# A change to a kernel

A Trainium2 kernel in raw Bass. Each change is traced through the code before it is run; then its result is given, and at the end why.

## The inputs

From the reference program:

~~~python
kernel_name = 'mk_metaformer_d1_conv_nchw256_r2_3d605d'
~~~

The reference program's inputs, by name, type and shape:

~~~text
x: float32 [16, 128, 32, 32]
L0_conv_m1_Win: float32 [2048, 1024]
L0_conv_m1_convw: float32 [1024, 1, 4]
L0_conv_m1_convb: float32 [1024]
L0_conv_m1_Wx: float32 [68, 1024]
L0_conv_m1_Wdt: float32 [1024, 64]
L0_conv_m1_bdt: float32 [1024]
L0_conv_m1_Alog: float32 [1024, 2]
L0_conv_m1_D: float32 [1024]
L0_conv_m1_Wout: float32 [1024, 1024]
L0_conv_m2_Win: float32 [2048, 1024]
L0_conv_m2_convw: float32 [1024, 1, 4]
L0_conv_m2_convb: float32 [1024]
L0_conv_m2_Wx: float32 [68, 1024]
L0_conv_m2_Wdt: float32 [1024, 64]
L0_conv_m2_bdt: float32 [1024]
L0_conv_m2_Alog: float32 [1024, 2]
L0_conv_m2_D: float32 [1024]
L0_conv_m2_Wout: float32 [1024, 1024]
L0_conv_ln1_g: float32 [1024]
L0_conv_ln1_b: float32 [1024]
L0_conv_ln2_g: float32 [1024]
L0_conv_ln2_b: float32 [1024]
L0_conv_W_mid: float32 [128, 128]
L0_conv_W_spa: float32 [1024, 1024]
L0_conv_b_spa: float32 [1024]
L0_conv_W_res: float32 [128, 128]
L0_ffn_W_gat: float32 [128, 16]
L0_ffn_att_src: float32 [4, 4]
L0_ffn_att_dst: float32 [4, 4]
L0_ffn_b_gat: float32 [16]
L0_ffn_ln_gamma: float32 [16]
L0_ffn_ln_beta: float32 [16]
L0_ffn_W1: float32 [4, 128, 256]
L0_ffn_b1: float32 [4, 256]
L0_ffn_W2: float32 [4, 256, 128]
L0_ffn_b2: float32 [4, 128]
L0_ffn_edge_index: int32 [2, 524288]
~~~

## The kernel

This version passes the check below. Parts that the changes do not touch are left out, as marked.

~~~python
from contextlib import ExitStack
import concourse.bass as bass
from concourse import mybir
ALU = mybir.AluOpType
ACT = mybir.ActivationFunctionType
AX = mybir.AxisListType
F32 = mybir.dt.float32
BF16 = mybir.dt.bfloat16
I32 = mybir.dt.int32
P = 128
LOG_P = 7
B, C, S = 16, 128, 1024
NT = B * C
KC = S // P
DTR, NST, DCONV = 64, 2, 4
XD = DTR + 2 * NST
QW = 512
NQ = NT // QW
HALF = S // QW
# ... lines 20 to 23 left out
HEADS, EXP = 4, 4
H16 = HEADS * EXP
# ... lines 26 to 40 left out
ROW = H16 + 2 * HEADS
TR = 256
SUMS = HEADS * (EXP + 1)
class Chain:
    def __init__(self, eng, sem, base=0):
        self.eng, self.sem, self.base, self.n = eng, sem, base, 0
    def mark(self, ins):
        self.n += 1
        ins.then_inc(self.sem, 1)
        return self.n
    def wait(self, mark):
        self.eng.wait_ge(self.sem, self.base + mark)
    def __call__(self, ins, wait_apart=None):
        self.n += 1
        ins.then_inc(self.sem, 1)
        if wait_apart:
            wait_apart(self.eng, (self.sem, self.base + self.n))
        else:
            self.eng.wait_ge(self.sem, self.base + self.n)
    def end(self, per):
        assert self.n == per, (self.n, per)
# ... lines 62 to 91 left out
WIN, WOUT = 3, 4
PAIRS = 16
NQ_ALL = B * S // QW
SLOTS = 7
# ... lines 96 to 99 left out
def sort_places(plan):
    stages, groups = {}, {}
    tick, turn, last = 0, 0, None
    def place(n):
        return (n // PRE_TICKS - B, n % PRE_TICKS) if n < B * PRE_TICKS else divmod(n - B * PRE_TICKS, TICKS)
    for n, (kind, _, _) in enumerate(plan):
        if kind == TURN:
            t, q = last
            first = PACKETS * (t + 1) + TURN_LAG[min(q, TICKS - 1)]
            for g in range(KF // QW):
                groups[divmod(first + g, PACKETS)] = (turn, g)
            turn += 1
            tick = B * PRE_TICKS + TICKS * (t + 2) + (1 if q >= TICKS - 1 else 0)
        elif kind == FLIP:
            stages.setdefault(last, []).append(n)
        else:
            last = place(tick)
            stages.setdefault(last, []).append(n)
            tick += 1
    return stages, groups
def unit_chunks(t, y):
    s, d = divmod(t - OUT_AT, KC)
    at = UNITS * d + UNITS // 3 * y
    return [4 * KC * s + u for u in range(at, at + UNITS // 3) if u < 4 * KC and 0 <= s < NI]
# ... lines 124 to 132 stand in the diff
            return (where or ctx).enter_context(nc.psum_tensor(name, shape, dt))
        sorted_d, first_d, len_d, sums_d, r_d, sz_d, xt_d, v_d, tab_d = (
            scr[k] for k in ("sorted", "first", "len", "sums", "r", "sz", "xt", "v", "tab"))
        s_passed = sem("s_passed")
        def wait_apart(eng, *waits):
            for sem_, n in waits:
                eng.wait_ge(sem_, n)
            eng.sem_inc(s_passed, 1)
        ident = sb("ident", [P, P], F32)
        eps5 = sb("eps5", [P, 1], F32)
        eps6 = sb("eps6", [P, 1], F32)
# ... lines 144 to 147 left out
        x_in = a["x"].rearrange("b c h w -> b c (h w)")
        plan = sort_plan()
        stages, groups = sort_places(plan)
        turns = [n for n, step in enumerate(plan) if step[0] == TURN]
        done_at = [0]
        for kind, _, _ in plan:
            done_at.append(done_at[-1] + {UP: 4, BOTH: 4, FLIP: 2, TURN: 0}[kind])
        def keys_in(n):
            return sum(1 for kind, _, _ in plan[:n] if kind != FLIP) % 2
        def half_done(n, half):
            kind, s, _ = plan[n - 1]
            return done_at[n - 1] + (done_at[n] - done_at[n - 1]) // 2 * (half + 1) if s == LOG_F - 1 else done_at[n]
        with ExitStack() as st, nc.Block() as block:
            w = [{k: a[f"m{m}_{k}"] for k in ("WinT", "convw", "convb", "WxT", "WdtT", "bdt", "Alog", "D", "WoutT")}
# ... lines 162 to 165 left out
            w_in = sb("w_in", [P, WIN, KC, P], F32, st)
            w_out = sb("w_out", [P, WOUT, S], F32, st)
# ... lines 168 to 172 left out
            area = sb("area", [P, 5, S], F32, st)
# ... lines 174 to 187 left out
            stats = sb("stats", [P, HALF, 6], F32, st)
# ... lines 189 to 203 left out
            in_ps = ps("in_ps", [P, 2, QW], F32, st)
            dt_ps = ps("dt_ps", [P, QW], F32, st)
            turn_ps = ps("turn_ps", [P, QW], F32, st)
            out_ps = ps("out_ps", [P, 4, QW], F32, st)
            relu, soft, dec0, dec1, dtu = ([temps[:, i, x, :] for x in range(2)] for i in range(5))
            w_res = bc[:, 0, 0:P]
            b_spa = temps[0:1, 0].rearrange("p x n -> p (x n)")
            w_spa = act[:, 0:2].rearrange("p x k n -> p (x k n)").rearrange("p (k n) -> p k n", n=S)
            xin = [area[:, n, :] for n in (0, 1)]
            r1 = area[:, 2, :]
            r2 = [area[:, n, :] for n in (3, 4)]
            ln_g, ln_b, sn = (area[:, n, :] for n in range(3))
            xo = [area[:, n, :] for n in (3, 4)]
            raw = [act[:, 2].rearrange("p k n -> p (k n)").bitcast(I32),
# ... lines 218 to 278 stand in the diff
                return per * s + (1 if jj == 0 else 1 + 2 * NST + jj) if b is None else per * s + (2 + b if b >= 0 else 0)
            def layer(s):
                return s // NQ
            ends = [image_end(n) for n in range(2 * B)]
            firsts_at = {(e, (1, 2, 4, 2)[n % 4]): n for n, e in enumerate(ends)}
            roots_at = {(e + (n % 4 == 2), (1, 2, 0, 2)[n % 4]): n for n, e in enumerate(ends)}
            seconds_at = {(e + (n % 4 > 0), (3, 0, 2, 0)[n % 4]): n for n, e in enumerate(ends)}
            mids_at = {(e + 1 + (n % 4 == 2), (3, 6, 3, 6)[n % 4]): n for n, e in enumerate(ends[:B])}
            outs_at = {e + 1 + (n % 4 == 2): n for n, e in enumerate(ends)}
            rests_at = {e - (n % 4 != 2): n for n, e in enumerate(ends) if n >= B}
            search = KC * (NI - 1) + KC + 2
# ... lines 290 to 296 left out
            @block.sync
            def _(sp):
                def load_in(n):
                    if n < 2 * NJ:
                        j, z = divmod(n, 2)
                        if n >= WIN:
                            was_j, was_z = divmod(n - WIN, 2)
                            sp.wait_ge((s_mx, s_mz)[was_z], was_j + 1)
                        at = (j % KC) * P + z * S
                        sp.dma_start(w_in[:, n % WIN], w[layer(j // KC)]["WinT"].rearrange("(k p) n -> p k n", p=P)
                                     [:, :, at:at + P]).then_inc(s_win[n % WIN], 16)
                def load_out(c):
                    if c < KC * 2 * B:
                        if c >= WOUT:
                            sp.wait_ge(s_oc, c - WOUT + 1)
                        k = c % KC
                        sp.dma_start(w_out[:, c % WOUT], w[c // (KC * B)]["WoutT"][k * P:(k + 1) * P, :])\
                            .then_inc(s_wout[c % WOUT], 16)
                def load_dt(j):
                    if 0 <= j < NJ:
                        if j >= 2:
                            sp.wait_ge(s_dtm, dt_use(j - 2) + 1)
                        at = (j % KC) * P
                        sp.dma_start(w_dt[:, j % 2], w[layer(j // KC)]["WdtT"][:, at:at + P]).then_inc(s_wdt[j % 2], 16)
                def load_x(m):
                    sp.dma_start(w_x[:], w[m]["WxT"].rearrange("(k p) n -> p k n", p=P)).then_inc(s_wx, 16)
                def load_ln(m):
                    for to, name in ((ln_g, "g"), (ln_b, "b")):
                        sp.dma_start(to, a[f"ln{m + 1}_{name}"].rearrange("(o n) -> o n", o=1).partition_broadcast(P)
                                     .rearrange("p o n -> p (o n)")).then_inc(s_gb, 16)
                def load_xt(s):
                    sp.dma_start(xT[:, s % 2], xt_d[s]).then_inc(s_xt[s % 2], 16)
                def load_image(b):
                    if b < B:
                        if b >= 2:
                            sp.wait_ge(s_pt, b - 1)
                        sp.dma_start(xin[b % 2], x_in[b]).then_inc(s_px[b % 2], 16)
                load_image(0)
                load_image(1)
                for n in range(2):
                    sp.dma_start(raw[n], a["edges"][n].rearrange("(p c) -> p c", p=P)).then_inc(s_edges, 16)
                sp.dma_start(w_spa, a["w_spaT"].rearrange("(k p) n -> p k n", p=P)).then_inc(s_pw, 16)
                sp.dma_start(b_spa, a["b_spa"].rearrange("(o n) -> o n", o=1)).then_inc(s_pw, 16)
                sp.dma_start(w_res, a["w_resT"]).then_inc(s_pw, 16)
                sp.dma_start(w_mid[:], a["w_midT"]).then_inc(s_pw, 16)
                load_x(0)
                for m in range(2):
                    with nc.allow_non_contiguous_dma(reason="small parameters, one to a partition"):
                        for to, of in ((conv_w[:, m], w[m]["convw"].rearrange("(k p) o t -> p k (o t)", p=P)),
# ... lines 346 to 349 left out
                            sp.dma_start(to, of).then_inc(s_small, 16)
# ... lines 351 to 356 left out
                for b in range(B):
                    load_image(b + 2)
                    if b % 4 == 3:
                        sp.wait_ge(s_xs, b + 1)
                        sp.dma_start(xt_d[b // 4], xT[:, b // 4 % 2]).then_inc(s_xst[b // 4 % 2], 16)
                    if b:
                        sp.wait_ge(s_r2, b)
                        sp.dma_start(r_d[b - 1], r2[(b - 1) % 2]).then_inc(s_rst[(b - 1) % 2], 16)
                for x in range(2):
                    sp.wait_ge(s_xst[x], 32)
                    sp.wait_ge(s_pa, B)
                    load_xt(x)
                sp.wait_ge(s_r2, B)
                sp.dma_start(r_d[B - 1], r2[(B - 1) % 2]).then_inc(s_rst[(B - 1) % 2], 16)
                for x in range(2):
                    sp.wait_ge(s_rst[x], 16 * B // 2)
                load_ln(0)
                sorted_out = False
                for t in range(STEPS):
# ... lines 376 to 379 left out
                    if 1 <= t <= NJ:
                        j = t - 1
                        sp.wait_ge(s_ez, j + 1)
                        sp.dma_start(sz_d[j], zst[:, j % 2, :]).then_inc(s_zs[j % 2], 16)
# ... lines 384 to 386 left out
                    if 0 <= j < NJ:
                        if j >= 2:
                            sp.wait_ge(s_y, j - 1)
                        sp.wait_ge(s_zs[j % 2], 16 * (j // 2 + 1))
                        sp.dma_start(gz[:, j % 2, :], sz_d[j]).then_inc(s_gz[j % 2], 16)
                    if t % KC == 0 and 2 <= t // KC + 1 < NQ:
                        s = t // KC + 1
                        sp.wait_ge(s_mz, KC * (s - 1))
                        load_xt(s)
                    if t % KC == 2 and NQ <= t // KC + 1 < NI:
                        s = t // KC + 1
                        sp.wait_ge(s_mz, KC * (s - 1))
                        for x in range(2):
                            sp.wait_ge(s_xos[x], 16 * 2 * (s - NQ + 1))
                        load_xt(s)
                    if t == KC * NQ + 1:
                        sp.wait_ge(s_dtm, dt_use(KC * (NQ - 1), -1) + 1)
                        load_x(1)
                    n = outs_at.get(t - 1)
                    if n is not None and n < B:
                        sp.wait_ge(s_xo, n + 1)
                        sp.dma_start(xt_d[NQ + n // 4].rearrange("p k (i c) -> p i k c", i=4)[:, n % 4],
                                     xo[n % 2].rearrange("p (k c) -> p k c", k=KC)).then_inc(s_xos[n % 2], 16)
                        if n == B - 1:
                            sp.wait_ge(s_sn, B)
                            load_ln(1)
                    elif n is not None:
                        sp.wait_ge(s_v, n - B + 1)
                        sp.dma_start(v_d[n - B], xo[n % 2]).then_inc(s_vst[n % 2], 16)
                    n = rests_at.get(t)
                    if n is not None:
                        i = n - B
                        if i >= 2:
                            sp.wait_ge(s_vst[n % 2], 16 * (i // 2))
                        else:
                            sp.wait_ge(s_xos[n % 2], 16 * B // 2)
                        sp.dma_start(xo[n % 2], r_d[i]).then_inc(s_rx[n % 2], 16)
# ... lines 424 to 426 left out
                    if t == search - 1:
                        sp.wait_ge(s_const, 3)
                        sp.dma_start(sorted_d[NE:NE + P, :].rearrange("(o c) x -> o (c x)", o=1),
                                     pad).then_inc(s_stored, 16)
                        sp.wait_ge(s_cmp, done_at[-1])
                        last = keys[keys_in(len(plan))]
                        sp.dma_start(sorted_d[0:NE, :].rearrange("(p c) o -> p (c o)", p=P),
                                     last[:].bitcast(I32)).then_inc(s_stored, 16)
                        with nc.allow_non_contiguous_dma(reason="one key of a row"):
                            sp.dma_start(first_d[:, :], last[:, 0:1]).then_inc(s_first, 16)
                        sp.wait_ge(s_first, 16)
                        sp.wait_ge(s_mz, NJ)
                        sp.dma_start(firsts, first_d[:, :].rearrange("p o -> o p").partition_broadcast(P)
                                     .rearrange("p o n -> p (o n)")).then_inc(s_first, 16)
                    if t == search + 3:
                        sp.wait_ge(s_len, 1)
                        with nc.allow_non_contiguous_dma(reason="one length of a row"):
                            sp.dma_start(len_d[:, :], len_f[:]).then_inc(s_lend, 16)
# ... lines 445 to 450 left out
            def _(g):
                g.memset(ident[:], 0.0).then_inc(s_const, 1)
                g.memset(eps5[:], 1e-5)
                g.memset(eps6[:], 1e-6)
                for x in range(2):
                    g.memset(padded[x][:], 0.0)
                g.iota(part_i[:], pattern=[[0, 1]], base=0, channel_multiplier=1)
                g.wait_ge(s_const, 1)
                g.affine_select(out=ident[:], in_=ident[:], compare_op=ALU.not_equal, fill=1.0, base=0,
                                pattern=[[-1, P]], channel_multiplier=1).then_inc(s_const, 1)
                g.wait_ge(s_mz, NJ)
                g.memset(pad, NO_KEY).then_inc(s_const, 1)
                g.wait_ge(s_rowi, 1)
                g.wait_ge(s_stored, 32)
                for x in range(2):
                    g.indirect_dma_start(row_of[x].bitcast(I32), None,
                                         sorted_d[0:NE, :].rearrange("(r c) o -> r (c o)", c=KF),
                                         bass.IndirectOffsetOnAxis(ap=row_i[:, x:x + 1], axis=0)).then_inc(s_rows, 16)
                g.wait_ge(s_rows, 32)
            @block.tensor
            def _(t_):
                def turn(place):
                    if place in groups:
                        n, g = groups[place]
                        old = keys[keys_in(turns[n])]
                        t_.wait_ge(s_cmp, half_done(turns[n], g // (GB // 2)))
                        t_.wait_ge(s_tev, n * GB + g)
                        for k in range(QW // P):
                            last = t_.transpose(turn_ps[:, k * P:(k + 1) * P],
                                                old[:, g * QW + k * P:g * QW + (k + 1) * P], ident[:])
                        last.then_inc(s_turn, 1)
# ... lines 482 to 601 left out
            def _(s_):
# ... lines 603 to 610 left out
                def normalise(b):
                    if b < B:
                        s_.wait_ge(s_pd, 2 * b + 1)
                        s_.activation(dev8[:], mv8[:, :, 1], ACT.Sqrt, bias=eps6[:, 0:1]).then_inc(s_pn, 1)
                        s_.wait_ge(s_pd, 2 * b + 2)
                        if b % 4 == 0 and b >= 2 * 4:
                            s_.wait_ge(s_xst[b // 4 % 2], 16 * (b // 8))
                        if b == 4:
                            s_.wait_ge(s_keys, 1)
                        if b >= 8:
                            s_.wait_ge(s_pm, b - 7)
                        for k in range(KC):
                            last = s_.activation(xT[:, b // 4 % 2, k, (b % 4) * P:(b % 4 + 1) * P],
                                                 out_ps[:, k // 4, (k % 4) * P:(k % 4 + 1) * P], ACT.Identity,
                                                 bias=shift8[:, k:k + 1], scale=rstd8[:, k:k + 1])
                        last.then_inc(s_xs, 1)
                def evacuate(j):
# ... lines 628 to 636 left out
                    s_.activation(act[:, s % 3, jj, :], src, ACT.Identity, bias=conv_b[:, m, jj:jj + 1],
                                  scale=conv_w[:, m, jj, 3:4]).then_inc(s_ex, 1)
# ... lines 639 to 646 left out
                def softplus(j):
                    x, m, jj = j % 2, layer(j // KC), j % KC
                    bias = dt_b[:, m, jj:jj + 1]
# ... lines 650 to 748 left out
            def _(v):
                ck = Chain(v, s_ck)
                kc, ks, kl, kb = (Chain(v, x) for x in (s_pck, s_cch, s_lch, s_bch))
                def statistics(b):
                    if b < B:
                        v.wait_ge(s_pt, b + 1)
                        for k in range(KC):
                            op = v.bn_stats(stats8[:, k, :], out_ps[:, k // 4, (k % 4) * P:(k % 4 + 1) * P])
                        kc(op)
                        v.wait_ge(s_xs, b)
                        for k in range(KC):
                            op = v.bn_aggr(mv8[:, k, :], stats8[:, k, :])
                        op.then_inc(s_pd, 1)
                        v.wait_ge(s_pd, 2 * b + 1)
                        v.wait_ge(s_pn, b + 1)
                        kc(v.reciprocal(rstd8[:], dev8[:]))
                        v.scalar_tensor_tensor(out=shift8[:], in0=mv8[:, :, 0], scalar=-1.0, in1=rstd8[:],
                                               op0=ALU.mult, op1=ALU.mult).then_inc(s_pd, 1)
# ... lines 767 to 773 left out
                def sort_stage(n):
                    kind, s, b = plan[n]
                    x = keys_in(n)
                    for half in range(2):
# ... lines 778 to 785 left out
                        else:
                            part = keys[x][:, half * KF // 2:(half + 1) * KF // 2]
                            v.tensor_scalar(part, part, sign[:, b:b + 1], None, ALU.mult).then_inc(s_cmp, 1)
# ... lines 789 to 791 left out
                def conv(j):
                    if j < NJ:
                        x, s, jj = j % 2, j // KC, j % KC
                        acc = act[:, s % 3, jj, :].rearrange("p (b n) -> p b n", n=P)
                        v.wait_ge(s_ex, j + 1)
                        for tap in (2, 1, 0):
# ... lines 798 to 802 left out
                            else:
                                op.then_inc(s_cv, 1)
                def step_size(j):
                    if 0 <= j < NJ:
                        v.wait_ge(s_soft, j + 1)
                        v.tensor_tensor(soft[j % 2], soft[j % 2], relu[j % 2], ALU.add).then_inc(s_dt, 1)
                def scan(j):
                    if 0 <= j < NJ:
# ... lines 811 to 813 left out
                        v.wait_ge(s_dt, j + 1)
                        v.wait_ge(s_u, j + 1)
                        kb(v.tensor_tensor(dtu[x], soft[x], u, ALU.mult))
                        v.wait_ge(s_dte, dt_use(KC * s, 2 * NST - 1) + 1)
                        kb(v.tensor_tensor(h0, dtu[x], bc[:, 0, :], ALU.mult))
                        v.wait_ge(s_dec, j + 1)
# ... lines 820 to 837 left out
                        v.wait_ge(s_gz[x], 16 * (j // 2 + 1))
                        v.tensor_tensor(u, h0, gz[:, x, :], ALU.mult).then_inc(s_y, 1)
                def norm_first(n):
                    v.wait_ge(s_oc, KC * (n + 1))
# ... lines 842 to 844 left out
                    v.bn_aggr(mv[:, n % 2, :], stats[:].rearrange("p h n -> p (h n)")).then_inc(s_ln1, 1)
                    v.wait_ge(s_ln1, n + 1)
                def norm_second(n):
                    v.wait_ge(s_dev, n + 1)
                    kl(v.reciprocal(rstd[:], dev[:, n % 2, :]))
                    if n < B:
                        v.wait_ge(s_mid, n)
                    v.tensor_scalar(sn, out_ps[:, 2 * (n % 2):2 * (n % 2) + 2].rearrange("p h n -> p (h n)"),
                                    mv[:, n % 2, 0:1], rstd[:, 0:1], ALU.subtract, ALU.mult).then_inc(s_ls, 1)
                    v.wait_ge(s_ls, n + 1)
                    v.wait_ge(s_gb, 32 * (n // B + 1))
                    kl(v.tensor_tensor(sn, sn, ln_g, ALU.mult))
                    v.tensor_tensor(sn, sn, ln_b, ALU.add).then_inc(s_sn, 1)
                    v.wait_ge(s_sn, n + 1)
                    if n >= B:
                        v.wait_ge(s_rx[n % 2], 16 * ((n - B) // 2 + 1))
                        v.tensor_tensor(xo[n % 2], xo[n % 2], sn, ALU.add).then_inc(s_rs, 1)
                        v.wait_ge(s_rs, n - B + 1)
# ... lines 863 to 884 left out
                v.wait_ge(s_edges, 32)
# ... lines 886 to 895 left out
                v.tensor_scalar(first, dst_i.bitcast(F32), NO_KEY_F, None, ALU.min).then_inc(s_keys, 1)
                v.wait_ge(s_keys, 1)
# ... lines 898 to 902 left out
                v.wait_ge(s_small, 160)
                v.wait_ge(s_rate, 2)
                bounds = bin_key[:].bitcast(F32)
                for t in range(STEPS):
# ... lines 907 to 917 left out
                    if t == search:
                        v.wait_ge(s_first, 32)
# ... lines 920 to 922 left out
                        ck(v.tensor_reduce(n_rows[:], before, AX.X, ALU.add))
                        ck(v.tensor_scalar(row_f[:], n_rows[:], -1.0, 0.0, ALU.add, ALU.max))
                        v.tensor_copy(row_i[:], row_f[:]).then_inc(s_rowi, 1)
                    if t == search + 2:
                        v.wait_ge(s_rows, 32)
                        v.wait_ge(s_oc, 4 * KC * (NI - 2))
# ... lines 929 to 931 left out
                        for y in range(2):
                            op = v.tensor_reduce(n_in[:, y:y + 1], less[y], AX.X, ALU.add)
                        ck(op)
                        ck(v.scalar_tensor_tensor(out=ends_f[:], in0=row_f[:], scalar=float(KF), in1=n_in[:],
                                                  op0=ALU.mult, op1=ALU.add))
                        ck(v.tensor_copy(row_pos[:], ends_f[:, 0:1]))
                        v.tensor_tensor(len_f[:], ends_f[:, 1:2], ends_f[:, 0:1], ALU.subtract).then_inc(s_len, 1)
                    if t == search + 5:
                        v.wait_ge(s_lend, 32)
                        ck(v.tensor_reduce(len_max[:], len_row, AX.X, ALU.max))
                        ck(v.tensor_scalar(slots_i[:], len_max[:], float(P + 1 + 2 * FR - 1), None, ALU.add))
                        ck(v.tensor_scalar(slots_i[:], slots_i[:], LOG_2FR, None, ALU.logical_shift_right))
                        ck(v.tensor_copy(len_max[:], slots_i[:]))
                        ck(v.tensor_scalar(rounds_i[:], len_max[:], float(PAIRS + 1), float(PAIRS), ALU.max,
                                           ALU.subtract))
        tok_t = sb("tokens", [P, B, S], F32)
        ys = sb("ys", [P, SLOTS, EXP, QW], F32)
# ... lines 949 to 1068 stand in the diff
        s_got = [sem("s_got0"), sem("s_got1")]
        s_mch = sem("s_mch")
        s_fall = sem("s_fall")
        s_fell = sem("s_fell")
        s_w = sem("s_w")
        s_packed = sem("s_packed")
        s_block = sem("s_block")
        s_app = sem("s_app")
        s_reset = sem("s_reset")
        s_free = sem("s_free")
        s_turned = sem("s_turned")
        s_copied = sem("s_copied")
# ... lines 1081 to 1087 left out
        with ExitStack() as st, nc.Block() as block:
# ... lines 1089 to 1107 left out
            got = sb("got", [P, 2, FR, ROW], F32, st)
            by_value = sb("by_value", [P, ROW, FR], F32, st)
            hold0 = sb("hold0", [P, HEADS, F1], F32, st)
            hold1 = sb("hold1", [P, HEADS, F1], F32, st)
            a_dst = sb("a_dst", [P, HEADS, F1], F32, st)
            sink = sb("sink", [P, HEADS, F1], F32, st)
# ... lines 1114 to 1118 left out
            add = sb("add", [P, HEADS, EXP + 1, F1], F32, st)
# ... lines 1120 to 1140 left out
            def _(sp):
                sp.dma_start(w1[:], a["W1"].rearrange("e d f -> d e f")).then_inc(s_mw, 16)
                sp.dma_start(w2[:], a["W2"].rearrange("e (f p) d -> p e f d", p=P)).then_inc(s_mw, 16)
                with nc.allow_non_contiguous_dma(reason="small parameters, one to a partition"):
                    sp.dma_start(b1[:], a["b1"].rearrange("e (f p) -> p e f", p=P)).then_inc(s_mw, 16)
                sp.dma_start(b2[:], a["b2"].rearrange("(o e) d -> o e d", o=1)).then_inc(s_mw, 16)
                for g in range(NQ_ALL - SLOTS):
                    sp.wait_ge(s_yc, EXP * (g + 1))
                    sp.dma_start(y_d[g], ys[:, g % SLOTS].rearrange("p e n -> p (e n)")).then_inc(s_yst[g % SLOTS], 16)
                for n in range(SLOTS):
                    sp.wait_ge(s_yst[n], 16 * len(range(n, NQ_ALL - SLOTS, SLOTS)))
            @block.tensor
            def _(t):
                def hidden(n):
                    if n < NQ_ALL * EXP:
                        g, e = divmod(n, EXP)
                        if n >= 2:
                            t.wait_ge(s_gelu, n - 1)
                        for f in range(FH):
                            last = t.matmul(hid_ps[:, n % 2, f], w1[:, e, f * P:(f + 1) * P],
                                            tokens[:, g * QW:(g + 1) * QW], start=True, stop=True)
                        last.then_inc(s_hid, 1)
                t.wait_ge(s_mw, 64)
                hidden(0)
                for n in range(NQ_ALL * EXP):
                    e = n % EXP
                    hidden(n + 1)
                    if n >= 2:
                        t.wait_ge(s_yc, n - 1)
                    t.matmul(y_ps[:, n % 2], ident[0:1, 0:1].to_broadcast([1, P]),
                             b2[:, e, :].unsqueeze(1).to_broadcast([1, QW // P, P]), start=True, stop=False)
                    t.wait_ge(s_gelu, n + 1)
                    for c in range(QW // P):
                        for f in range(FH):
                            last = t.matmul(y_ps[:, n % 2, c * P:(c + 1) * P], hid[:, n % 2, f, c * P:(c + 1) * P],
                                            w2[:, e, f, :], start=False,
                                            stop=(c == QW // P - 1 and f == FH - 1))
                    last.then_inc(s_yp, 1)
            @block.gpsimd
            def _(g):
# ... lines 1181 to 1198 left out
                def load_keys():
                    g.indirect_dma_start(edge_k[:], None, sorted_d[:, :],
                                         bass.IndirectOffsetOnAxis(ap=key_at[:, 0:1], axis=0)).then_inc(s_key, 16)
# ... lines 1202 to 1206 left out
                def append(y):
                    g.indirect_dma_start(sums_d[:, :], bass.IndirectOffsetOnAxis(ap=out_at[:, y, 0:1], axis=0),
                                         sums[:, y].rearrange("p f x -> p (f x)"), None).then_inc(s_app, 16)
                g.wait_ge(s_reset, 1)
                load_keys()
                def pair():
                    for y in range(2):
                        g.wait_ge(s_idx, 1)
                        g.sem_clear(s_idx)
# ... lines 1216 to 1218 left out
                        g.sem_clear(s_block)
# ... lines 1220 to 1229 left out
            def _(v):
# ... lines 1231 to 1256 left out
                def compute(ck, y):
                    row = by_value[:]
# ... lines 1259 to 1321 left out
            def _(s):
# ... lines 1323 to 1380 left out
        with ExitStack() as st, nc.Block() as block:
# ... lines 1382 to 1407 left out
            def _(sp):
# ... lines 1409 to 1437 left out
            def _(t):
                t.wait_ge(s_nv, 3)
                for e in range(EXP):
                    last = t.transpose(g_ps[:, e, :], by_expert[:, e, :], ident[:])
                last.then_inc(s_gt, 1)
                for q in range(NQ_ALL):
                    if q >= SLOTS:
                        t.wait_ge(s_ring[q % R], 16 * (q // R + (1 if q % R >= SLOTS else 0)))
                    if q >= 2:
                        t.wait_ge(s_fin, q - 1)
                    for c in range(CH):
                        n = CH * q + c
                        t.wait_ge(s_dv, n + 1)
                        t.wait_ge(s_da, n + 1)
                        for e in range(EXP):
                            last = t.matmul(out_ps[:, q % 2, c * P:(c + 1) * P],
                                            rings[q % R][:, e * QW + c * P:e * QW + (c + 1) * P],
                                            diag[:, n % 4, e, :], start=(e == 0), stop=(e == EXP - 1))
                        last.then_inc(s_mix, 1)
            @block.scalar
            def _(s):
                s.wait_ge(s_nv, 1)
                s.activation(vec[1][:], vec[0][:], ACT.Sqrt, bias=eps5[:, 0:1], scale=1.0 / H16).then_inc(s_na, 1)
                s.wait_ge(s_nv, 2)
                s.activation(e_score[:], rank[:], ACT.Exp).then_inc(s_na, 1)
                s.wait_ge(s_gt, 1)
                s.activation(g_tok[:], g_ps[:], ACT.Copy).then_inc(s_gt, 1)
                s.wait_ge(s_gt, 2)
                for q in range(NQ_ALL):
                    for c in range(CH):
                        n = CH * q + c
                        if n >= 4:
                            s.wait_ge(s_mix, n - 3)
                        for e in range(EXP // 2, EXP):
                            j = CH * order[q] + c
                            op = s.activation(diag[:, n % 4, e, :], ident[:], ACT.Copy, scale=g_tok[:, e, j:j + 1])
                        op.then_inc(s_da, 1)
            @block.vector
            def _(v):
# ... lines 1477 to 1574 left out
~~~

## The check

Each version is built for the chip and then run in the instruction-level simulator with its race detector on. The run must end, and the outputs must be finite and agree with the reference within bounds. A version can fail by a data race, a semaphore race, a deadlock, NaN or inf, wrong values, a read of memory that it has not written, or a refusal by the build. The simulator fills memory that was never written with NaN and refuses most reads of bytes that still belong to an earlier tile.

## Change 1, to the kernel above

~~~diff
--- before.py
+++ after.py
@@ -124,9 +124,14 @@
 def program(nc, a, stop=99):
     ctx = ExitStack()
     scr = a["scratch"]
+    first_sems = []
     def sem(name):
         return ctx.enter_context(nc.semaphore(name))
+    def first_sem(name):
+        first_sems.append(stage.enter_context(nc.semaphore(name)))
+        return first_sems[-1]
     with ctx:
+        stage = ctx.enter_context(ExitStack())
         def sb(name, shape, dt, where=None):
             return (where or ctx).enter_context(nc.sbuf_tensor(name, shape, dt))
         def ps(name, shape, dt, where=None):
@@ -218,61 +223,62 @@
                    xT[:, 1].rearrange("p k n -> p (k n)").bitcast(I32)]
             GB = KF // QW
             s_edges, s_keys, s_ck, s_cmp, s_turn, s_tev = (
-                sem(n) for n in ("s_edges", "s_keys", "s_ck", "s_cmp", "s_turn", "s_tev"))
-            s_stored, s_first, s_rowi, s_rows, s_len, s_lend = (
-                sem(n) for n in ("s_stored", "s_first", "s_rowi", "s_rows", "s_len", "s_lend"))
-            s_small = sem("s_small")
-            s_rate = sem("s_rate")
-            s_pw = sem("s_pw")
-            s_px = [sem("s_px0"), sem("s_px1")]
-            s_pt = sem("s_pt")
-            s_pm = sem("s_pm")
-            s_pd = sem("s_pd")
-            s_pn = sem("s_pn")
-            s_xs = sem("s_xs")
-            s_pa = sem("s_pa")
-            s_r1 = sem("s_r1")
-            s_pb = sem("s_pb")
-            s_r2 = sem("s_r2")
-            s_rst = [sem("s_rst0"), sem("s_rst1")]
-            s_xst = [sem("s_xst0"), sem("s_xst1")]
-            s_pck = sem("s_pck")
-            s_win = [sem(f"s_win{n}") for n in range(WIN)]
-            s_wout = [sem(f"s_wout{n}") for n in range(WOUT)]
-            s_xt = [sem("s_xt0"), sem("s_xt1")]
-            s_wx = sem("s_wx")
-            s_wdt = [sem("s_wdt0"), sem("s_wdt1")]
-            s_mx = sem("s_mx")
-            s_mz = sem("s_mz")
-            s_ex = sem("s_ex")
-            s_cch = sem("s_cch")
-            s_cv = sem("s_cv")
-            s_u = sem("s_u")
-            s_ez = sem("s_ez")
-            s_zs = [sem("s_zs0"), sem("s_zs1")]
-            s_gz = [sem("s_gz0"), sem("s_gz1")]
-            s_dtm = sem("s_dtm")
-            s_dte = sem("s_dte")
-            s_ach = sem("s_ach")
-            s_soft = sem("s_soft")
-            s_dt = sem("s_dt")
-            s_dec = sem("s_dec")
-            s_bch = sem("s_bch")
-            s_y = sem("s_y")
-            s_oc = sem("s_oc")
-            s_lch = sem("s_lch")
-            s_ln1 = sem("s_ln1")
-            s_dev = sem("s_dev")
-            s_gb = sem("s_gb")
-            s_ls = sem("s_ls")
-            s_sn = sem("s_sn")
-            s_mid = sem("s_mid")
-            s_xo = sem("s_xo")
-            s_xos = [sem("s_xos0"), sem("s_xos1")]
-            s_rx = [sem("s_rx0"), sem("s_rx1")]
-            s_rs = sem("s_rs")
-            s_v = sem("s_v")
-            s_vst = [sem("s_vst0"), sem("s_vst1")]
+                first_sem(n) for n in ("s_edges", "s_keys", "s_ck", "s_cmp", "s_turn", "s_tev"))
+            s_stored, s_first, s_rowi, s_len, s_lend = (
+                first_sem(n) for n in ("s_stored", "s_first", "s_rowi", "s_len", "s_lend"))
+            s_rows = sem("s_rows")
+            s_small = first_sem("s_small")
+            s_rate = first_sem("s_rate")
+            s_pw = first_sem("s_pw")
+            s_px = [first_sem("s_px0"), first_sem("s_px1")]
+            s_pt = first_sem("s_pt")
+            s_pm = first_sem("s_pm")
+            s_pd = first_sem("s_pd")
+            s_pn = first_sem("s_pn")
+            s_xs = first_sem("s_xs")
+            s_pa = first_sem("s_pa")
+            s_r1 = first_sem("s_r1")
+            s_pb = first_sem("s_pb")
+            s_r2 = first_sem("s_r2")
+            s_rst = [first_sem("s_rst0"), first_sem("s_rst1")]
+            s_xst = [first_sem("s_xst0"), first_sem("s_xst1")]
+            s_pck = first_sem("s_pck")
+            s_win = [first_sem(f"s_win{n}") for n in range(WIN)]
+            s_wout = [first_sem(f"s_wout{n}") for n in range(WOUT)]
+            s_xt = [first_sem("s_xt0"), first_sem("s_xt1")]
+            s_wx = first_sem("s_wx")
+            s_wdt = [first_sem("s_wdt0"), first_sem("s_wdt1")]
+            s_mx = first_sem("s_mx")
+            s_mz = first_sem("s_mz")
+            s_ex = first_sem("s_ex")
+            s_cch = first_sem("s_cch")
+            s_cv = first_sem("s_cv")
+            s_u = first_sem("s_u")
+            s_ez = first_sem("s_ez")
+            s_zs = [first_sem("s_zs0"), first_sem("s_zs1")]
+            s_gz = [first_sem("s_gz0"), first_sem("s_gz1")]
+            s_dtm = first_sem("s_dtm")
+            s_dte = first_sem("s_dte")
+            s_ach = first_sem("s_ach")
+            s_soft = first_sem("s_soft")
+            s_dt = first_sem("s_dt")
+            s_dec = first_sem("s_dec")
+            s_bch = first_sem("s_bch")
+            s_y = first_sem("s_y")
+            s_oc = first_sem("s_oc")
+            s_lch = first_sem("s_lch")
+            s_ln1 = first_sem("s_ln1")
+            s_dev = first_sem("s_dev")
+            s_gb = first_sem("s_gb")
+            s_ls = first_sem("s_ls")
+            s_sn = first_sem("s_sn")
+            s_mid = first_sem("s_mid")
+            s_xo = first_sem("s_xo")
+            s_xos = [first_sem("s_xos0"), first_sem("s_xos1")]
+            s_rx = [first_sem("s_rx0"), first_sem("s_rx1")]
+            s_rs = first_sem("s_rs")
+            s_v = first_sem("s_v")
+            s_vst = [first_sem("s_vst0"), first_sem("s_vst1")]
             def dt_use(j, b=None):
                 s, jj = divmod(j, KC)
                 per = KC + 1 + 2 * NST
@@ -949,120 +955,165 @@
         tokens = tok_t[:].rearrange("p b n -> p (b n)")
         y_d, x2_d = scr["y"], scr["x2"]
         s_tw = sem("s_tw")
-        s_tv = sem("s_tv")
-        s_ta = sem("s_ta")
-        s_tp = sem("s_tp")
-        s_tab = sem("s_tab")
-        s_xv = [sem("s_xv0"), sem("s_xv1")]
-        s_x2 = [sem("s_x20"), sem("s_x21")]
-        s_inv = sem("s_inv")
+        s_wt = sem("s_wt")
+        s_xv = [sem(f"s_xv{n}") for n in range(3)]
+        s_x2 = [sem(f"s_x2{n}") for n in range(3)]
+        s_add = sem("s_add")
+        s_tt = sem("s_tt")
+        s_bn = sem("s_bn")
+        s_st = sem("s_st")
+        s_std = sem("s_std")
+        s_sh = sem("s_sh")
+        s_norm = sem("s_norm")
+        s_bk = sem("s_bk")
+        s_tk = sem("s_tk")
+        s_h = sem("s_h")
+        s_row = sem("s_row")
+        s_tab = [sem("s_tab0"), sem("s_tab1")]
         with ExitStack() as st, nc.Block() as block:
-            stat_ps = ps("stat_ps", [P, 2, HALF, QW], F32, st)
-            h_ps = ps("h_ps", [P, KC, H16], F32, st)
-            tn = sb("tn", [P, S], F32, st)
-            dv = sb("dv", [P, S], F32, st)
+            tok_ps = ps("tok_ps", [P, 2, KC, P], F32, st)
+            chan_ps = ps("chan_ps", [P, KC, P], F32, st)
+            h_ps = ps("h_ps", [P, 2, KC, ROW], F32, st)
+            x_v = sb("x_v", [P, 3, S], F32, st)
+            x_raw = sb("x_raw", [P, 3, S], F32, st)
+            x2 = sb("x2", [P, 3, S], F32, st)
+            normed = sb("normed", [P, 2, KC, P], F32, st)
             rows = sb("rows", [P, 2, KC, ROW], F32, st)
-            weighed = sb("weighed", [P, KC, HEADS, EXP], F32, st)
-            weighed2 = sb("weighed2", [P, KC, HEADS, EXP], F32, st)
-            x2 = ys[:, 0].rearrange("p e n -> p (e n)")[:, 0:2 * S].rearrange("p (y n) -> p y n", y=2)
-            x_raw = ys[:, 1].rearrange("p e n -> p (e n)")[:, 0:2 * S].rearrange("p (y n) -> p y n", y=2)
-            inv_c = sb("inv_c", [P, P], F32, st)
-            w_gat = sb("w_gat", [P, H16], F32, st)
-            att_s = sb("att_s", [P, H16], F32, st)
-            att_d = sb("att_d", [P, H16], F32, st)
-            mean_ps, var_ps = (stat_ps[:, i].rearrange("p h n -> p (h n)") for i in range(2))
-            NV, NA, NP = 8, 3, 3
-            full = [P, KC, HEADS, EXP]
+            st8 = sb("st8", [P, KC, 6], F32, st)
+            mean8 = sb("mean8", [P, 2, KC, 2], F32, st)
+            std8 = sb("std8", [P, KC], F32, st)
+            scale8 = sb("scale8", [P, 2, KC], F32, st)
+            bias8 = sb("bias8", [P, 2, KC], F32, st)
+            w_row = sb("w_row", [P, ROW], F32, st)
+            w_att = sb("w_att", [P, 2, HEADS, EXP], F32, st)
+            att = sb("att", [P, 2, H16], F32, st)
             @block.sync
             def _(sp):
-                sp.dma_start(w_gat[:], a["W_gat"]).then_inc(s_tw, 16)
-                for to, name in ((att_s, "att_src"), (att_d, "att_dst")):
-                    sp.dma_start(to[:], a[name].rearrange("(o h) e -> o (h e)", o=1).partition_broadcast(P)
+                def load(b):
+                    if b < B:
+                        if b >= 3:
+                            sp.wait_ge(s_add, b - 2)
+                        for to, of in ((x_v, v_d), (x_raw, x_in)):
+                            sp.dma_start(to[:, b % 3, :], of[b]).then_inc(s_xv[b % 3], 16)
+                def store_rows(b):
+                    sp.wait_ge(s_row, b + 1)
+                    with nc.allow_non_contiguous_dma(reason="a row of the table to a node"):
+                        sp.dma_start(tab_d[b * S:(b + 1) * S, :].rearrange("(t p) f -> p t f", p=P),
+                                     rows[:, b % 2]).then_inc(s_tab[b % 2], 16)
+                load(0)
+                load(1)
+                for used in first_sems:
+                    sp.sem_clear(used)
+                sp.dma_start(w_row[:, 0:H16], a["W_gat"]).then_inc(s_tw, 16)
+                for n, name in enumerate(("att_src", "att_dst")):
+                    sp.dma_start(att[:, n, :], a[name].rearrange("(o h) e -> o (h e)", o=1).partition_broadcast(P)
                                  .rearrange("p o n -> p (o n)")).then_inc(s_tw, 16)
-                def store_rows(bb, y):
-                    sp.wait_ge(s_tv, NV * (2 * bb + y) + NV)
-                    with nc.allow_non_contiguous_dma(reason="a row of the table to a node"):
-                        sp.dma_start(tab_d[bass.ds((2 * bb + y) * S, S), :].rearrange("(t p) f -> p t f", p=P),
-                                     rows[:, y]).then_inc(s_tab, 16)
-                def load_x(b, y):
-                    for to, of in ((x2, v_d), (x_raw, x_in)):
-                        sp.dma_start(to[:, y, :], of[bass.ds(b, 1)].rearrange("o c s -> (o c) s"))\
-                            .then_inc(s_xv[y], 16)
-                def store_x2(b, y):
-                    sp.wait_ge(s_tv, NV * b + 2)
-                    sp.dma_start(x2_d[bass.ds(b, 1)].rearrange("o c s -> (o c) s"), x2[:, y, :]).then_inc(s_x2[y], 16)
-                for y in range(2):
-                    load_x(y, y)
-                with sp.Fori(0, B // 2 - 1) as bb:
-                    for y in range(2):
-                        store_x2(2 * bb + y, y)
-                        sp.wait_ge(s_x2[y], 16 * bb + 16)
-                        load_x(2 * bb + y + 2, y)
-                        store_rows(bb, y)
-                for y in range(2):
-                    store_x2(B - 2 + y, y)
-                    store_rows(B // 2 - 1, y)
-                for y in range(2):
-                    sp.wait_ge(s_x2[y], 16 * B // 2)
-                sp.wait_ge(s_tab, 16 * B)
+                for b in range(B):
+                    load(b + 2)
+                    sp.wait_ge(s_add, b + 1)
+                    sp.dma_start(x2_d[b], x2[:, b % 3, :]).then_inc(s_x2[b % 3], 16)
+                    if b >= 2:
+                        store_rows(b - 2)
+                for b in (B - 2, B - 1):
+                    store_rows(b)
+                for n in range(3):
+                    sp.wait_ge(s_x2[n], 16 * len(range(n, B, 3)))
+                for n in range(2):
+                    sp.wait_ge(s_tab[n], 16 * B // 2)
+            @block.gpsimd
+            def _(g):
+                for b in range(B):
+                    g.wait_ge(s_xv[b % 3], 32 * (b // 3 + 1))
+                    if b >= 3:
+                        g.wait_ge(s_tt, b - 2)
+                        g.wait_ge(s_x2[b % 3], 16 * (b // 3))
+                    g.tensor_tensor(x2[:, b % 3, :], x_v[:, b % 3, :], x_raw[:, b % 3, :], ALU.add).then_inc(s_add, 1)
+            @block.tensor
+            def _(t):
+                def turn(b):
+                    if b < B:
+                        t.wait_ge(s_add, b + 1)
+                        if b >= 2:
+                            t.wait_ge(s_norm, b - 1)
+                        for k in range(KC):
+                            last = t.transpose(tok_ps[:, b % 2, k, :], x2[:, b % 3, k * P:(k + 1) * P], ident[:])
+                        last.then_inc(s_tt, 1)
+                def project(b):
+                    if b >= 0:
+                        t.wait_ge(s_tk, b + 1)
+                        if b >= 2:
+                            t.wait_ge(s_row, b - 1)
+                        for k in range(KC):
+                            last = t.matmul(h_ps[:, b % 2, k, :], tok_t[:, b, k * P:(k + 1) * P], w_row[:],
+                                            start=True, stop=True)
+                        last.then_inc(s_h, 1)
+                turn(0)
+                t.wait_ge(s_wt, 1)
+                for b in range(B):
+                    turn(b + 1)
+                    t.wait_ge(s_norm, b + 1)
+                    t.wait_ge(s_tk, b)
+                    for k in range(KC):
+                        last = t.transpose(chan_ps[:, k, :], normed[:, b % 2, k, :], ident[:])
+                    last.then_inc(s_bk, 1)
+                    project(b - 1)
+                project(B - 1)
             @block.vector
             def _(v):
-                v.memset(inv_c[:], 1.0 / C).then_inc(s_inv, 1)
+                ck = Chain(v, s_bn)
+                def statistics(b):
+                    if b < B:
+                        v.wait_ge(s_tt, b + 1)
+                        for k in range(KC):
+                            op = v.bn_stats(st8[:, k, :], tok_ps[:, b % 2, k, :])
+                        ck(op)
+                        for k in range(KC):
+                            op = v.bn_aggr(mean8[:, b % 2, k, :], st8[:, k, :])
+                        op.then_inc(s_st, 1)
+                        v.wait_ge(s_st, b + 1)
+                        v.wait_ge(s_std, b + 1)
+                        if b >= 2:
+                            v.wait_ge(s_norm, b - 1)
+                        ck(v.reciprocal(scale8[:, b % 2, :], std8[:]))
+                        v.scalar_tensor_tensor(out=bias8[:, b % 2, :], in0=mean8[:, b % 2, :, 0], scalar=-1.0,
+                                               in1=scale8[:, b % 2, :], op0=ALU.mult, op1=ALU.mult).then_inc(s_sh, 1)
+                def table(b):
+                    if b >= 0:
+                        v.wait_ge(s_h, b + 1)
+                        if b >= 2:
+                            v.wait_ge(s_tab[b % 2], 16 * (b // 2))
+                        v.tensor_copy(rows[:, b % 2], h_ps[:, b % 2]).then_inc(s_row, 1)
                 v.wait_ge(s_tw, 48)
-                with v.Fori(0, B // 2) as bb:
-                    for y in range(2):
-                        b = 2 * bb + y
-                        ck = Chain(v, s_tv, NV * b)
-                        wait_apart(v, (s_xv[y], 32 * bb + 32))
-                        ck(v.tensor_tensor(x2[:, y, :], x2[:, y, :], x_raw[:, y, :], ALU.add))
-                        v.wait_ge(s_tp, NP * b + 1)
-                        v.wait_ge(s_ta, NA * b)
-                        ck(v.tensor_tensor(tn[:], x2[:, y, :], mean_ps, ALU.subtract))
-                        v.wait_ge(s_ta, NA * b + 2)
-                        ck(v.reciprocal(dv[:], dv[:]))
-                        ck(v.tensor_tensor(tn[:], tn[:], dv[:], ALU.mult))
-                        v.wait_ge(s_tp, NP * b + 3)
-                        wait_apart(v, (s_tab, 16 * (b - y)))
-                        h_view = rows[:, y, :, 0:H16].rearrange("p t (h e) -> p t h e", e=EXP)
-                        ck(v.tensor_copy(rows[:, y, :, 0:H16], h_ps[:]))
-                        for att, prod_ in ((att_s, weighed), (att_d, weighed2)):
-                            op = v.tensor_tensor(prod_[:], h_view, att[:].rearrange("p (h e) -> p h e", e=EXP)
-                                                 .unsqueeze(1).to_broadcast(full), ALU.mult)
-                        ck(op)
-                        ck(v.tensor_reduce(rows[:, y, :, H16:H16 + HEADS], weighed[:], AX.X, ALU.add))
-                        ck(v.tensor_reduce(rows[:, y, :, H16 + HEADS:ROW], weighed2[:], AX.X, ALU.add))
-                        ck.end(NV)
+                for n in range(2):
+                    op = v.tensor_tensor(w_att[:, n].rearrange("p h e -> p (h e)"), w_row[:, 0:H16], att[:, n, :], ALU.mult)
+                ck(op)
+                v.tensor_reduce(w_row[:, H16:ROW].rearrange("p (n h) -> p n h", n=2), w_att[:], AX.X,
+                                ALU.add).then_inc(s_wt, 1)
+                statistics(0)
+                for b in range(B):
+                    statistics(b + 1)
+                    table(b - 1)
+                table(B - 1)
             @block.scalar
             def _(s):
-                with s.Fori(0, B) as b:
-                    s.wait_ge(s_tv, NV * b + 2)
-                    s.activation(dv[:], tn[:], ACT.Square).then_inc(s_ta, 1)
-                    s.wait_ge(s_tp, NP * b + 2)
-                    s.wait_ge(s_ta, NA * b + 1)
-                    s.activation(dv[:], var_ps, ACT.Sqrt, bias=eps5[:, 0:1]).then_inc(s_ta, 1)
-                    wait_apart(s, (s_tv, NV * b + 4))
-                    s.activation(tokens[:, bass.ds(b * S, S)], tn[:], ACT.Copy).then_inc(s_ta, 1)
-            @block.tensor
-            def _(t):
-                t.wait_ge(s_tw, 48)
-                t.wait_ge(s_inv, 1)
-                with t.Fori(0, B // 2) as bb:
-                    for y in range(2):
-                        b = 2 * bb + y
-                        t.wait_ge(s_tv, NV * b + 1)
-                        for h in range(HALF):
-                            last = t.matmul(stat_ps[:, 0, h], inv_c[:], x2[:, y, h * QW:(h + 1) * QW],
-                                            start=True, stop=True)
-                        last.then_inc(s_tp, 1)
-                        t.wait_ge(s_ta, NA * b + 1)
-                        for h in range(HALF):
-                            last = t.matmul(stat_ps[:, 1, h], inv_c[:], dv[:, h * QW:(h + 1) * QW],
-                                            start=True, stop=True)
-                        last.then_inc(s_tp, 1)
-                        t.wait_ge(s_tv, NV * b + 4)
+                def normalise(b):
+                    if b < B:
+                        s.wait_ge(s_st, b + 1)
+                        s.wait_ge(s_sh, b)
+                        s.activation(std8[:], mean8[:, b % 2, :, 1], ACT.Sqrt, bias=eps5[:, 0:1]).then_inc(s_std, 1)
+                        s.wait_ge(s_sh, b + 1)
+                        if b >= 2:
+                            s.wait_ge(s_bk, b - 1)
                         for k in range(KC):
-                            last = t.matmul(h_ps[:, k, :], tn[:, k * P:(k + 1) * P], w_gat[:], start=True, stop=True)
-                        last.then_inc(s_tp, 1)
+                            last = s.activation(normed[:, b % 2, k, :], tok_ps[:, b % 2, k, :], ACT.Identity,
+                                                bias=bias8[:, b % 2, k:k + 1], scale=scale8[:, b % 2, k:k + 1])
+                        last.then_inc(s_norm, 1)
+                normalise(0)
+                for b in range(B):
+                    s.wait_ge(s_bk, b + 1)
+                    s.activation(tok_t[:, b, :], chan_ps[:].rearrange("p k n -> p (k n)"), ACT.Copy).then_inc(s_tk, 1)
+                    normalise(b + 1)
+        stage.close()
         s_gc = sem("s_gc")
         s_key = sem("s_key")
         s_idx = sem("s_idx")
~~~

### Trace

1. The hunks, in order.
 - Hunk 1 adds `first_sems`, `first_sem` and an ExitStack `stage` inside `ctx`.
 - Hunk 2 moves the first block's printed semaphores to `first_sem`, except `s_rows`.
 - Hunk 3 rewrites the normalise and table block. PSUM is `tok_ps`, `chan_ps`, `h_ps`. SBUF is three-slot `x_v`, `x_raw`, `x2`, two-slot `normed`, `rows`, `mean8`, `scale8`, `bias8`, and single `st8`, `std8`, `w_row`, `w_att`, `att`. SP clears the old semaphores, and `stage.close()` frees them after the block.

2. Semaphore lifetime. Can a clear meet a live wait? `for used in first_sems: sp.sem_clear(used)` sits in the second `nc.Block()`, while every printed wait on those semaphores is in the first block. None of the new block's waits names one of them. `s_tw`, `s_xv` and the rest come from `sem` while `stage` is still open, so they cannot be the same hardware semaphores. Reuse can start at the earliest at `s_gc = sem("s_gc")`, after this block. The printed later blocks use `s_turned`, not `s_turn`, and `s_key`, not `s_keys`. The tail of the first SP program is left out, so its last DMA waits are unseen.

3. Space. `tok_t` is 65,536 B and `ys` 7·4·512·4 = 57,344 B. The new block adds 3·12,288 = 36,864, `normed` 8,192, `rows` 1,536 and under 1.5 KiB of small tiles. The sum is about 170 KB against 208 KiB usable. PSUM holds `tok_ps` 8,192 B (4 banks), `chan_ps` 4,096 B (2) and `h_ps` 2·8·24·4 = 1,536 B (1), which makes 7 of 8 banks.

4. Loads and the GpSimd add. Each load raises `s_xv[b % 3]` by 32. For b=0 the wait is 32, for b=3 it is 64, for b=15 it is 192. `load(3)` waits `s_add` ≥ 1, so image 0 was consumed. The second pair on a semaphore therefore starts only after the first was complete and met, and no partial counts mix. The add at b=3 waits `s_tt` ≥ 1 and `s_x2[0]` ≥ 16, so both readers of x2 slot 0 have finished. At b=15 these are 13 and 80; image 12 is the fifth store on slot 0, and 5·16 = 80. All operands are SBUF, legal for GpSimd.

5. `tok_ps`. `turn(2)` waits `s_norm` ≥ 1, so ACT has left half 0; DVE left it earlier, because `normalise(0)` needs `s_sh` from `statistics(0)`. The halves are two whole banks each. DVE on image b+1 and ACT on image b therefore use different banks.

6. Statistics chain. `bn_stats` then `ck(op)` closes the read of `st8`. `bn_aggr` raises `s_st`, and `v.wait_ge(s_st, b + 1)` precedes the read of `mean8`. ACT rewrites `std8` for b after `s_sh` ≥ b, so the previous reciprocal is over. `scale8` slot 0 at b=2 waits `s_norm` ≥ 1, the end of `normalise(0)`. The reciprocal is waited on through `ck` before `bias8` reads it. `bn_aggr` of b=2 rewrites `mean8` slot 0; `statistics(1)` already waited `s_std` ≥ 2, which ACT raised after `s_sh` ≥ 1, so both reads of that slot are finished.

7. `normed`, `chan_ps`, `tok_t`. `normalise(2)` waits `s_bk` ≥ 1, after the transposes of image 0. PE waits `s_tk` ≥ b before rewriting `chan_ps`. ACT reads it after `s_bk` ≥ b+1, and `project(b)` waits `s_tk` ≥ b+1. The copy is [P, 1024] on both sides.

8. Values. The old code averaged over the 128 channel partitions of each column. The transpose puts channels in the free dimension, and `bn_stats`/`bn_aggr` give mean and variance over the same 128 numbers. `x·scale − mean·scale` with `scale = 1/sqrt(var + 1e-5)` is the same normalisation. The attention columns become Σ W·att: `w_att` [P,2,4,4] reduced to [P,2,4] and laid as `(n h)`, so source is 16..19 and destination 20..23, as before. PE waits `s_wt`, raised after DVE met `s_tw` ≥ 48 = 3·16. Nothing unwritten is multiplied.

9. Table. `project(b)` waits `s_row` ≥ b−1, so `table(b-2)` has left its half. `table(2)` waits `s_tab[0]` ≥ 16, `table(15)` waits `s_tab[1]` ≥ 112 = seven stores. The final waits are 128 each, eight stores of 16. Image b covers rows b·S..b·S+1023, with node t·128+p from partition p, matching matmul block k.

10. Does `h_ps` collide? Both 768 B halves lie in one bank. Bytes are disjoint, but `project(b)` can run with `table(b-1)` as far as its direct waits go: it asks only for `table(b-2)`. The Trainium skill's PSUM page states that a TensorE write and a VectorE read of one bank and quadrant at once raise an error, even at disjoint columns. Nothing formal orders the pair. In time, `project(b)` stands behind the wait `s_norm` ≥ b+2, that is, behind eight ACT instructions that follow `statistics(b+1)`. DVE starts `table(b-1)` right after those statistics, on `s_h` ≥ b from the preceding PE trip. Its copy is 192 elements, well under one microsecond by the cycle formulas, against over two for the eight ACTIVATEs. A collision would need `table(b-1)` held by `s_tab`, for a store issued about two trips earlier.

11. `start=True` on sixteen matmul regions of one bank: each is a single start-and-stop product, so clearing the bits of another half loses no accumulation and leaves its data.

12. Deadlock. SP at b=2 waits `s_row` ≥ 1 with `load(4)` already issued. Row 0 needs PE trip 1 (`turn(2)`, so `s_add` ≥ 3, available) and DVE `statistics(2)`. `normalise(2)` needs `s_bk` ≥ 2, raised in PE trip 1 before `project(0)`. Nothing on this path to row 0 waits on SP's later work. In the last trip, `turn(16)`, `statistics(16)` and `normalise(16)` do nothing, `project(15)` waits `s_tk` ≥ 16, and `table(15)` follows.

13. Weighing. Bytes, counts and values close. The riskiest new access is the shared `h_ps` bank. Its bytes are closed by `t.wait_ge(s_row, b - 1)`, and its bank is separated by the ACT work between, not by a semaphore. A bank-wide ordering check would report B. Early release of semaphores is the second risk, covered by the clears and the block boundary. The forecast is a pass.

Verdict before the run: it passes the check (chance of passing: 70 in 100).

### Result

The version failed with a data race.

~~~text
PsumBankConflict: PSUM bank conflict (core 0): PE WRITE(h_ps) and the earlier DVE READ(h_ps) both use PSUM bank 6, partitions 0-31, and nothing orders them: the earlier instruction is DVE instruction #2430 and engine PE is only synchronized with DVE instructions through #2429.
Prior Instruction I-12665 : DVE TensorCopy wait:S[s_h]>=1 out=[dt.float32@rows_set:[[384, 128], [1, 192]]] in=[dt.float32@h_ps_set:[[384, 128], [1, 192]]]  update:S[s_row]++1
Current Instruction I-12189 :  PE Matmult wait:S[s_tk]>=2 out=[dt.float32@h_ps_set+192:[[384, 128], [1, 24]]] in=[dt.float32@w_row_set:[[24, 128], [1, 24]], dt.float32@tokens_set+1024:[[16384, 128], [1, 128]]] start_tensor_calc=True stop_tensor_calc=True tile_size=(128, 128) tile_position=(0, 0) 
~~~

## Trying a fix

Step 10 found this fault. Bank 6 holds both halves of `h_ps`: PE's `s_tk` ≥ 2 write at offset 192 is `project(1)`, and DVE's `s_h` ≥ 1 read is `table(0)`. One bank per half separates them; the existing `s_row` wait orders reuse of each half.

~~~diff
--- before.py
+++ after.py
@@ -974,5 +974,5 @@
             tok_ps = ps("tok_ps", [P, 2, KC, P], F32, st)
             chan_ps = ps("chan_ps", [P, KC, P], F32, st)
-            h_ps = ps("h_ps", [P, 2, KC, ROW], F32, st)
+            h_ps = ps("h_ps", [P, 2, KC, QW // KC], F32, st)
             x_v = sb("x_v", [P, 3, S], F32, st)
             x_raw = sb("x_raw", [P, 3, S], F32, st)
@@ -1045,5 +1045,5 @@
                             t.wait_ge(s_row, b - 1)
                         for k in range(KC):
-                            last = t.matmul(h_ps[:, b % 2, k, :], tok_t[:, b, k * P:(k + 1) * P], w_row[:],
+                            last = t.matmul(h_ps[:, b % 2, k, 0:ROW], tok_t[:, b, k * P:(k + 1) * P], w_row[:],
                                             start=True, stop=True)
                         last.then_inc(s_h, 1)
@@ -1083,5 +1083,5 @@
                         if b >= 2:
                             v.wait_ge(s_tab[b % 2], 16 * (b // 2))
-                        v.tensor_copy(rows[:, b % 2], h_ps[:, b % 2]).then_inc(s_row, 1)
+                        v.tensor_copy(rows[:, b % 2], h_ps[:, b % 2, :, 0:ROW]).then_inc(s_row, 1)
                 v.wait_ge(s_tw, 48)
                 for n in range(2):
~~~

Each half becomes 8·64·4 = 2,048 B, exactly one bank, so `project(b)` and `table(b - 1)` use banks 6 and 7 in turn. PSUM is then full: 4 + 2 + 2 = 8 banks, as in the first block. The copy reads only the 24 written columns of each 64. No wait changes, so no deadlock is added. The remaining risk is a later fault in the unseen lines, such as a semaphore reused after `stage.close()`. Chance of passing: 85 in 100.

The patched version passed the check.

The pass confirms that one bank per half cures the fault without a new wait, keeping the two-slot `h_ps` and its overlap. It gives up the last free PSUM bank. The moved semaphores, their clears and `stage.close()` were in the run but not tested alone, and the patched version was not run on a chip. The printed lines show no other place to mend.

## Why change 1 failed

The rule comes from the Trainium skill's PSUM page: guard by bank × quadrant, not by bytes. Before the change a single `h_ps` had its matmuls behind `t.wait_ge(s_tv, NV * b + 4)`. The previous image's copy out of it was mark `NV * (b - 1) + 5`, so that wait covered the latest reader.

On a chip, overlap would raise `PSUM_COLLISION`, with wrong read data. Whether these two instructions would overlap in time was not run; ACT's work probably separates them, but guarantees nothing.

The trace in hindsight. Step 10 wrote "Nothing formal orders the pair", then closed it by comparing the length of a 192-element copy with eight ACTIVATEs. Step 13 repeated this as a bank "separated by the ACT work between, not by a semaphore". Duration is not order, and the check runs a race detector. For the reported `project(1)`, the last DVE increment that PE had met, through `s_norm` ≥ 3, was `s_sh` ≥ 3, raised by `statistics(2)`, one instruction before `table(0)`; that alone showed the gap. Step 10's wait `s_norm` ≥ b+2 is also false for `project(15)`: `normalise(16)` does nothing, and PE goes from `project(14)` to `project(15)` behind only `s_tk` ≥ 16 and `s_row` ≥ 14, neither of which covers `table(14)`. The `s_tk` wait needs one ACT copy, made ready by `s_bk` ≥ 16 before `project(14)`, so no eight ACTIVATEs stand between `table(14)` and `project(15)`. Step 10's claim that a collision would need `table(b-1)` held by `s_tab` is no ground for a pass either: the reported pair is unordered although `table(0)` has no such wait. The counts of steps 3, 4 and 9 hold. The early release and clears of semaphores, named as second risk, stay in the patched version, which passed.

To carry over. When a PSUM tile is double-buffered, work out whether the halves share a 2 KiB bank in the same 32-partition quadrant. If they do, give each half its own bank, or make the writer wait on a semaphore from the latest reader of either half; an estimate of durations cannot replace either.
